# A change to a kernel

A Trainium2 kernel in raw Bass. Each change is traced through the code before it is run; then its result is given, and at the end why.

## The inputs

From the reference program:

~~~python
kernel_name = 'mk_adaln_d1_jaxref_r8_610ca8'
~~~

The reference program's inputs, by name, type and shape:

~~~text
L0_attn_hidden_states: float32 [1, 1024, 512]
L0_attn_scales_q: float32 [4, 4096]
L0_attn_scales_k: float32 [4, 1024]
L0_attn_scales_v: float32 [4, 1024]
L0_attn_scales_o: float32 [32, 512]
L0_attn_qw_q: int32 [512, 4096]
L0_attn_qw_k: int32 [512, 1024]
L0_attn_qw_v: int32 [512, 1024]
L0_attn_qw_o: int32 [4096, 512]
L0_ffn_W_gate: float16 [1792, 512]
L0_ffn_W_up: float16 [1792, 512]
L0_ffn_W_down: float16 [512, 1792]
L0_c: float32 [1, 512]
L0_wmod: float32 [512, 3072]
~~~

## The kernel

This version passes the check below. Parts that the changes do not touch are left out, as marked.

~~~python
from contextlib import ExitStack
import concourse.bass as bass
from concourse import mybir
ALU = mybir.AluOpType
ACT = mybir.ActivationFunctionType
AX = mybir.AxisListType
F32 = mybir.dt.float32
F32R = mybir.dt.float32r
BF16 = mybir.dt.bfloat16
F16 = mybir.dt.float16
I32 = mybir.dt.int32
P = 128
S, H = 1024, 512
NH, NKV, HD = 32, 8, 128
HPG = NH // NKV
M = 1792
KT = H // P
ST = S // P
QB = 512
NB = S // QB
TPB = QB // P
UNITS = NB * HPG
TILES = UNITS * TPB
JOBS = 2 + 2 * HPG
JWK, JWV, JWQ, JWO = 0, 1, 2, 2 + HPG
SCALE = float(HD) ** -0.5
# ... lines 27 to 30 left out
def f32(ap):
    return ap.bitcast(F32)
# ... lines 33 to 35 left out
    def sbuf(self, name, shape, dt=F32):
        return self.ctx.enter_context(self.nc.sbuf_tensor(name, shape, dt))
    def psum(self, name, shape, dt=F32):
        return self.ctx.enter_context(self.nc.psum_tensor(name, shape, dt))
    def sem(self, name):
        return self.ctx.enter_context(self.nc.semaphore(name))
def normalise_phase(nc, tag, x_dram, x_sb, wmod_dram, c_dram, ident, hT_hi, hT_lo):
    ctx = ExitStack()
    with ctx:
        al = Allocator(nc, ctx)
        sbuf, psum, sem = al.sbuf, al.psum, (lambda n: al.sem(tag + n))
# ... lines 47 to 74 left out
        def _(dve):
# ... lines 76 to 95 left out
            dve.tensor_scalar(scale1[:, :], ps_mod[:, KT:2 * KT], 1.0, None, ALU.add).then_inc(mod_copied, 1)
            for n in range(NB * KT):
# ... lines 98 to 100 left out
                dve.tensor_tensor(hT_lo[:, kt, c], z[:, n % 2, :], f32(hT_hi[:, kt, c]),
                                  ALU.subtract).then_inc(lo_done, 1)
        @block.scalar
        def _(act):
            for b in range(NB):
                half = slice(b * TPB, (b + 1) * TPB)
                act.wait_ge(var_done, b + 1)
                act.activation(std[:, half], std[:, half], ACT.Sqrt).then_inc(std_done, 1)
# ... lines 109 to 111 left out
            for n in range(NB * KT):
                b, kt = n // KT, n % KT
# ... lines 114 to 116 left out
                act.activation(z[:, n % 2, :], ps_t[:, n % 2, :], ACT.Identity, bias=mod[:, kt:kt + 1],
                               scale=scale1[:, kt:kt + 1]).then_inc(modulated, 1)
                act.wait_ge(modulated, n + 1)
                act.copy(hT_hi[:, kt, b * QB:(b + 1) * QB], z[:, n % 2, :]).then_inc(hi_done, 1)
        @block.tensor
        def _(pe):
            pe.wait_ge(silu_done, 1)
            for j in range(2 * KT):
                for kt in range(KT):
                    mm = pe.matmul(ps_mod[:, j:j + 1], wmod[:, kt, j * P:(j + 1) * P], c_silu[:, kt:kt + 1],
                                   start=(kt == 0), stop=(kt == KT - 1))
            mm.then_inc(mod_ready, 1)
            for n in range(NB * KT):
                b, kt = n // KT, n % KT
# ... lines 131 to 134 left out
                for t in range(TPB):
                    mm = pe.transpose(ps_t[:, n % 2, t * P:(t + 1) * P], xn[:, b * TPB + t, kt * P:(kt + 1) * P],
                                      ident[:, :])
                mm.then_inc(turned, 1)
def chunks_of(n):
    b, t = n // (HPG * TPB), n % TPB
    first = n if b == 0 else HPG * TPB + 2 * (n - HPG * TPB)
    width = b * TPB + t + 1
    return [(first + k, TPB * k, min(TPB, width - TPB * k)) for k in range(b + 1)]
CHUNKS = HPG * TPB * 3
def attention_phase(nc, hT_hi, hT_lo, acc, ident, identb, maskb, wjobs, sjobs, cos_dram, sin_dram, r_scratch):
    ctx = ExitStack()
    with ctx:
        al = Allocator(nc, ctx)
        sbuf, psum, sem = al.sbuf, al.psum, al.sem
        cosT, sinT = sbuf("cosT", [P, S]), sbuf("sinT", [P, S])
        kT_hi, kT_lo = sbuf("kT_hi", [P, S], F32R), sbuf("kT_lo", [P, S], F32R)
        v_hi, v_lo = sbuf("v_hi", [P, ST, HD], F32R), sbuf("v_lo", [P, ST, HD], F32R)
        wk_hi, wk_lo = sbuf("wk_hi", [P, KT, HD], F32R), sbuf("wk_lo", [P, KT, HD], F32R)
        wv_hi, wv_lo = sbuf("wv_hi", [P, KT, HD], F32R), sbuf("wv_lo", [P, KT, HD], F32R)
        wq_hi = [sbuf(f"wq_hi{h}", [P, KT, HD], F32R) for h in range(HPG)]
        wq_lo = [sbuf(f"wq_lo{h}", [P, KT, HD], F32R) for h in range(HPG)]
        wo_hi = [sbuf(f"wo_hi{h}", [P, H], F32R) for h in range(HPG)]
        wo_lo = [sbuf(f"wo_lo{h}", [P, H], F32R) for h in range(HPG)]
# ... lines 159 to 167 stand in the diff
        r_spread = sbuf("r_spread", [P, 2, QB])
        neg_max = sbuf("neg_max", [P, 2])
        row_sum = sbuf("row_sum", [P, 2, TPB])
        row_recip = sbuf("row_recip", [P, 2, TPB])
# ... lines 172 to 178 stand in the diff
            sem(n) for n in ("k_proj", "k_swapped", "k_cos", "k_sin", "k_roped", "k_hi_done", "k_lo_done"))
        v_proj, v_copied, v_turned, v_hi_done, v_lo_done = (
            sem(n) for n in ("v_proj", "v_copied", "v_turned", "v_hi_done", "v_lo_done"))
        q_proj, q_swapped, q_cos, q_sin, q_roped, q_hi_done, q_lo_done = (
            sem(n) for n in ("q_proj", "q_swapped", "q_cos", "q_sin", "q_roped", "q_hi_done", "q_lo_done"))
        scores_ready, max_ready, probs_ready = sem("scores_ready"), sem("max_ready"), sem("probs_ready")
        turn_ready, turn_hi, turn_lo = sem("turn_ready"), sem("turn_hi"), sem("turn_lo")
        recip_ready, r_stored, r_loaded = sem("recip_ready"), sem("r_stored"), sem("r_loaded")
        ctx_ready, ctx_scaled, ctx_hi_done, ctx_lo_done = (
# ... lines 188 to 204 stand in the diff
            elif k == JWV:
                hi, lo = wv_hi, wv_lo
            elif k < JWO:
                hi, lo = wq_hi[k - JWQ], wq_lo[k - JWQ]
# ... lines 209 to 444 stand in the diff
                out = SCORES[n % 2]
                if t == 0:
# ... lines 447 to 455 stand in the diff
                for c0 in range(0, width, 512):
# ... lines 457 to 471 stand in the diff
                    mm.then_inc(turn_ready, 1)
            def times_v(g, u, side):
# ... lines 474 to 480 stand in the diff
                for j in range(tiles):
                    at = j + TPB * (1 - b)
                    pe.matmul(CTX[:, c], v_hi[:, j, :], pT_hi[:, at, c], start=(j == 0), stop=False)
                    pe.matmul(CTX[:, c], v_hi[:, j, :], pT_lo[:, at, c], start=False, stop=False)
                    mm = pe.matmul(CTX[:, c], v_lo[:, j, :], pT_hi[:, at, c], start=False, stop=(j == tiles - 1))
                if side == 1:
                    mm.then_inc(ctx_ready, 1)
            def project_out(tt, out):
                q = slice(tt * P, (tt + 1) * P)
                for h in range(HPG):
                    pe.matmul(out, ctx_hi[:, h, q], wo_hi[h][:, :], start=(h == 0), stop=False)
# ... lines 492 to 536 stand in the diff
    with ctx:
        al = Allocator(nc, ctx)
        xin = al.sbuf(tag + "xin", [P, ST, H])
        x_loaded, scaled, added = al.sem(tag + "x_loaded"), al.sem(tag + "scaled"), al.sem(tag + "added")
        block = ctx.enter_context(nc.Block())
        @block.sync
        def _(sp):
            sp.dma_start(xin[:, :, :], x_dram.rearrange("(t p) n -> p t n", p=P)).then_inc(x_loaded, 16)
        @block.vector
        def _(dve):
            for i in range(ST):
                dve.tensor_tensor(acc[:, i, :], acc[:, i, :], gate, ALU.mult).then_inc(scaled, 1)
                if i == 0:
                    dve.wait_ge(x_loaded, 16)
                dve.wait_ge(scaled, i + 1)
                dve.tensor_tensor(acc[:, i, :], acc[:, i, :], xin[:, i, :], ALU.add).then_inc(added, 1)
            dve.wait_ge(added, ST)
def gate_phase(nc, gates, wga_dram, wgb_dram, c_dram):
    ctx = ExitStack()
    with ctx:
# ... lines 557 to 561 left out
        loaded, silu_done, ready, step = (al.sem("g_" + n) for n in ("loaded", "silu_done", "ready", "step"))
        block = ctx.enter_context(nc.Block())
        @block.sync
        def _(sp):
            sp.dma_start(c_col[:, :], c_dram).then_inc(loaded, 16)
            for i, w in enumerate((wga_dram, wgb_dram)):
                sp.dma_start(wgate[:, :, i * H:(i + 1) * H], w.rearrange("(t p) n -> p t n", p=P)).then_inc(loaded, 16)
        @block.scalar
        def _(act):
# ... lines 571 to 573 left out
        def _(pe):
            pe.wait_ge(silu_done, 1)
            for i in range(2):
                for kt in range(KT):
                    mm = pe.matmul(ps_g[:, i, :], c_silu[:, kt:kt + 1].to_broadcast([P, P]),
                                   wgate[:, kt, i * H:(i + 1) * H], start=(kt == 0), stop=(kt == KT - 1))
            mm.then_inc(ready, 1)
        @block.vector
        def _(dve):
            dve.wait_ge(ready, 1)
            dve.tensor_scalar(sign[:, :, :], ps_g[:, :, :], 0.0, 2.0, ALU.is_ge, ALU.mult).then_inc(step, 1)
            dve.tensor_scalar(mag[:, :, :], ps_g[:, :, :], -1.0, None, ALU.mult).then_inc(step, 1)
# ... lines 586 to 590 left out
            dve.scalar_tensor_tensor(out=gates[:, :, :], in0=sign[:, :, :], scalar=-1.0, in1=mag[:, :, :],
                                     op0=ALU.add, op1=ALU.mult).then_inc(step, 1)
            dve.wait_ge(step, 5)
def ffn_phase(nc, hT_hi, hT_lo, x, gate, ffn_dram, out_dram):
    ctx = ExitStack()
    with ctx:
        al = Allocator(nc, ctx)
        sbuf, psum, sem = al.sbuf, al.psum, (lambda n: al.sem("ffn_" + n))
# ... lines 599 to 605 left out
        ps = psum("ffn_ps", [P, 8, 512])
# ... lines 607 to 612 left out
        def over_steps(eng, body, first=0, after=None):
# ... lines 614 to 628 left out
            def body(b, i, s):
                if isinstance(i, int):
                    if b == NB - 1:
                        return
                    i_next = 0
                else:
                    i_next = i + 1
                sp.wait_ge(down_cast, b * MT + i * 2 + s + 1)
                sp.dma_start(raw[:, s, :], ffn_dram[i_next * 2 + s]).then_inc(loaded[s], 16)
# ... lines 638 to 645 left out
            def body(b, i, s):
                m = b * MT + i * 2 + s
                act.wait_ge(gate_up, m + 1)
                act.activation(gated[:, s, :], ps[:, 2 * s, :], ACT.Silu).then_inc(silued, 1)
                act.wait_ge(product, m + 1)
                act.copy(mid_hi[s][:, :], mid[:, s, :]).then_inc(hi_done, 1)
# ... lines 652 to 659 left out
            def body(b, i, s):
                m = b * MT + i * 2 + s
                end = isinstance(i, int) and i == PAIRS - 1 and b == NB - 1
                dve.wait_ge(silued, m + 1)
                dve.tensor_tensor(mid[:, s, :], gated[:, s, :], ps[:, 2 * s + 1, :], ALU.mult).then_inc(product, 1)
                if not end:
                    cast_gu(b * PAIRS + i + 2, s)
                if not (end and s == 1):
                    if not (isinstance(m, int) and m == 0):
                        dve.wait_ge(down, m)
                    cast_down(1 - s)
                dve.wait_ge(hi_done, m + 1)
                dve.tensor_tensor(mid_lo[s][:, :], mid[:, s, :], f32(mid_hi[s][:, :]), ALU.subtract).then_inc(lo_done, 1)
# ... lines 673 to 684 left out
        def _(pe):
            def project(b, i, s):
# ... lines 687 to 697 left out
                mm.then_inc(gate_up, 1)
            def project_down(m, s, first=False, last=False):
# ... lines 700 to 704 left out
                mm.then_inc(down, 1)
            def body(b, i, s):
                project(b, i, s)
                m = b * MT + i * 2 + s
                if isinstance(i, int) and i == 0 and s == 0:
                    return
                first = isinstance(i, int) and i == 0
                if first and b:
                    pe.wait_ge(added, b * TPB)
                project_down(m - 1, 1 - s, first=first)
# ... lines 715 to 717 left out
def build(nc, x, wmod, c, wjobs, sjobs, ffn, cos, sin, ident_dram, masks_dram, r_scratch, out):
    ctx = ExitStack()
    with ctx:
        al = Allocator(nc, ctx)
        hT_hi, hT_lo = al.sbuf("hT_hi", [P, KT, S], F32R), al.sbuf("hT_lo", [P, KT, S], F32R)
        acc = al.sbuf("acc", [P, ST, H])
        ident = al.sbuf("ident", [P, P])
        masks = al.sbuf("masks", [P, 2, P], BF16)
        consts_loaded = al.sem("consts_loaded")
        with nc.Block() as block:
            @block.sync
            def _(sp):
                sp.dma_start(ident[:, :], ident_dram).then_inc(consts_loaded, 16)
                sp.dma_start(masks[:, :, :], masks_dram).then_inc(consts_loaded, 16)
                sp.wait_ge(consts_loaded, 32)
# ... lines 733 to 739 left out
def kernel(L0_attn_hidden_states, L0_attn_scales_q, L0_attn_scales_k, L0_attn_scales_v, L0_attn_scales_o,
# ... lines 741 to 747 left out
    def scale_by_head(s, heads):
        return s.reshape(KT, heads, HD).transpose(1, 0, 2).reshape(heads, H)
    def jobs(k, v, q, o):
        return np.ascontiguousarray(np.concatenate(
            [k[:, None], v[:, None], q.reshape(NKV, HPG, *q.shape[1:]), o.reshape(NKV, HPG, *o.shape[1:])], axis=1))
    def array(a):
        return np.asarray(a)
    wjobs = jobs(by_head(array(L0_attn_qw_k), NKV), by_head(array(L0_attn_qw_v), NKV),
                 by_head(array(L0_attn_qw_q), NH), array(L0_attn_qw_o).reshape(NH, HD, H))
    sjobs = jobs(scale_by_head(array(L0_attn_scales_k), NKV), scale_by_head(array(L0_attn_scales_v), NKV),
                 scale_by_head(array(L0_attn_scales_q), NH), array(L0_attn_scales_o))
    def ffn_side(w):
        return w.reshape(MT, P, KT, P).transpose(0, 3, 2, 1).reshape(MT, P, H)
# ... lines 761 to 768 stand in the diff
    masks = np.zeros((P, 2, P), bf16)
    masks[:, 0] = np.eye(P)
    masks[:, 1] = np.triu(np.full((P, P), 1e37), 1)
    arrays = {"x": array(L0_attn_hidden_states)[0], "wmod": array(L0_wmod), "c": np.ascontiguousarray(array(L0_c).reshape(KT, P).T), "wjobs": wjobs,
              "sjobs": sjobs, "ffn": ffn, "cos": cos, "sin": sin, "ident": np.eye(P, dtype=np.float32), "masks": masks}
    nc = bacc.Bacc("TRN2", target_bir_lowering=False, num_devices=1)
    aps = {n: nc.dram_tensor("in_" + n, a.shape, mybir.dt.from_np(a.dtype), kind="ExternalInput").ap()
           for n, a in arrays.items()}
    r_scratch = nc.dram_tensor("r_scratch", (2, QB), F32, kind="Internal").ap()
    out = nc.dram_tensor("out", (S, H), F32, kind="ExternalOutput").ap()
    build(nc, aps["x"], aps["wmod"], aps["c"], aps["wjobs"], aps["sjobs"], aps["ffn"], aps["cos"], aps["sin"],
          aps["ident"], aps["masks"], r_scratch, out)
    r = run_bass_kernel_spmd(nc, [{"in_" + n: a for n, a in arrays.items()}], core_ids=[0])
    return r.results[0]["out"].reshape(1, S, H)
~~~

## The check

Each version is built for the chip and then run in the instruction-level simulator with its race detector on. The run must end, and the outputs must be finite and agree with the reference within bounds. A version can fail by a data race, a semaphore race, a deadlock, NaN or inf, wrong values, a read of memory that it has not written, or a refusal by the build. The simulator fills memory that was never written with NaN and refuses most reads of bytes that still belong to an earlier tile. The race detector takes semaphore waits and drains, with what follows from them, as order. Queue order serves between TensorE's matmuls and transposes, except in the row-tile case below; on another engine it does not order a compute instruction's write after an earlier compute instruction's read, whatever the distance. It also counts as data races, when nothing orders them, two engines on one PSUM bank and 32-partition quadrant, reads included; two matmuls from different row tiles of one tiling mode into one bank and quadrant; and two Pool instructions in which different Q7 cores both read or both write the same 16 partitions, the cores being counted from each operand's start partition. A wait on an engine's compute instruction covers its earlier compute instructions. Most reads of SBUF or PSUM bytes last written under another tensor's name are refused, padding included.

## Change 1, to the kernel above

~~~diff
--- before.py
+++ after.py
@@ -159,9 +159,12 @@
         w_int, w_scale = sbuf("w_int", [P, 2, H], I32), sbuf("w_scale", [P, 2, H])
         w_full = sbuf("w_full", [P, 2, H])
         qT_hi, qT_lo = sbuf("qT_hi", [P, 2, QB], F32R), sbuf("qT_lo", [P, 2, QB], F32R)
-        swapped, roped, sined = sbuf("swapped", [P, QB]), sbuf("roped", [P, QB]), sbuf("sined", [P, QB])
+        swapped, roped = sbuf("swapped", [P, QB]), sbuf("roped", [P, QB])
+        cosed, sined = sbuf("cosed", [P, QB]), sbuf("sined", [P, QB])
         probs = sbuf("probs", [P, 2, S])
         vT = probs[:, 0, :]
+        roped_k = probs[:, 1, :].rearrange("p (a n) -> p a n", a=NB)
+        sined_k = sbuf("sined_k", [P, QB])
         pT_hi, pT_lo = sbuf("pT_hi", [P, ST, QB], F32R), sbuf("pT_lo", [P, ST, QB], F32R)
         ctx_hi, ctx_lo = sbuf("ctx_hi", [P, HPG, QB], F32R), sbuf("ctx_lo", [P, HPG, QB], F32R)
         ctx_full = sbuf("ctx_full", [P, QB])
@@ -172,7 +175,7 @@
         ps = psum("ps", [P, 8, 512])
         SCORES = [ps[:, 0:2, :].rearrange("p a n -> p (a n)"), ps[:, 2:4, :].rearrange("p a n -> p (a n)")]
         TURN, CTX, PROJ = [ps[:, 4, :], ps[:, 5, :]], ps[:, 6, :], ps[:, 7, :]
-        tables_loaded, zeroed = sem("tables_loaded"), sem("zeroed")
+        tables_loaded = sem("tables_loaded")
         w_loaded = [sem("w_loaded0"), sem("w_loaded1")]
         w_dequant, w_hi_done, w_lo_done = sem("w_dequant"), sem("w_hi_done"), sem("w_lo_done")
         k_proj, k_swapped, k_cos, k_sin, k_roped, k_hi_done, k_lo_done = (
@@ -188,17 +191,42 @@
             sem(n) for n in ("ctx_ready", "ctx_scaled", "ctx_hi_done", "ctx_lo_done"))
         out_ready, out_added = sem("out_ready"), sem("out_added")
         block = ctx.enter_context(nc.Block())
-        def over_groups(eng, body, before=None):
-            if before is not None:
-                before()
-            with eng.Fori(0, NKV - 1) as g:
-                body(g, False)
-            body(NKV - 1, True)
-        def jobs_in(u, last):
-            if u < HPG:
-                return [(JWO + u, False)]
-            todo = {HPG: [JWK, JWV], HPG + 1: [JWQ], HPG + 2: [JWQ + 1], HPG + 3: [JWQ + 2, JWQ + 3]}[u]
-            return [] if last else [(k, True) for k in todo]
+        OUT_AT = (HPG + 1, 0)
+        OUT_SLOTS = ((0, 1), (0, 2), (1, 0), (1, 1))
+        def over_groups(eng, body):
+            body(0, True, False)
+            with eng.Fori(1, NKV - 1) as g:
+                body(g, False, False)
+            body(NKV - 1, False, True)
+        JOBS_IN = ([], [], [JWO], [JWO + 1, JWO + 2], [JWO + 3, JWQ], [JWK, JWQ + 1], [JWV, JWQ + 2], [JWQ + 3])
+        AHEAD = JWO
+        def jobs_in(g, u, last):
+            before = sum(len(x) for x in JOBS_IN[:u])
+            jobs = []
+            for i, k in enumerate(JOBS_IN[u]):
+                if k >= JWO:
+                    jobs.append((g, k, AHEAD + g * JOBS + before + i, (before + i) % 2))
+                elif not last:
+                    jobs.append((g + 1, k, AHEAD + g * JOBS + before + i, (before + i) % 2))
+            return jobs
+        def all_jobs(g, last):
+            return [j for u in range(UNITS) for j in jobs_in(g, u, last)]
+        def out_tile(g, u, t, first):
+            for b, start in enumerate(OUT_AT):
+                if (u - start, t) in OUT_SLOTS and not (b == 1 and first):
+                    i = OUT_SLOTS.index((u - start, t))
+                    return b, i, g * ST + i - (TPB if b == 1 else 0)
+            return None
+        def q_quarters(u, t, last):
+            if last and u + 2 >= UNITS:
+                return []
+            if u in OUT_AT:
+                return {3: [0, 1, 2, 3]}.get(t, [])
+            if u - 1 in OUT_AT:
+                return {2: [0, 1], 3: [2, 3]}.get(t, [])
+            return {1: [0], 2: [1, 2], 3: [3]}.get(t, [])
+        def ctx_split_slot(u):
+            return (u + 2, 2) if u == HPG else (u + 2, 0)
         def w_parts(k):
             if k == JWK:
                 hi, lo = wk_hi, wk_lo
@@ -209,236 +237,283 @@
             else:
                 return wo_hi[k - JWO][:, :], wo_lo[k - JWO][:, :]
             return hi[:, :, :].rearrange("p t n -> p (t n)"), lo[:, :, :].rearrange("p t n -> p (t n)")
+        def turned_parts(n, j0, nj):
+            b, t = n // (HPG * TPB), n % TPB
+            at = j0 + TPB * (1 - b)
+            return pT_hi[:, at:at + nj, t * P:(t + 1) * P], pT_lo[:, at:at + nj, t * P:(t + 1) * P]
+        def chunk(bank, nj):
+            return TURN[bank][:, 0:nj * P].rearrange("p (j q) -> p j q", q=P)
+        KEYS, VALUES = [ps[:, 0, :], ps[:, 1, :]], [ps[:, 2, :], ps[:, 3, :]]
+        VTURN = ps[:, 4:6, :].rearrange("p a n -> p (a n)")
         @block.sync
         def _(sp):
-            def load_job(g, k):
-                slot = k % 2
+            def load_job(g, k, slot):
                 sp.dma_start(w_int[:, slot, :], wjobs[g, k]).then_inc(w_loaded[slot], 16)
                 sp.dma_start(w_scale[:, slot, :], sjobs[g, k].partition_broadcast(P)).then_inc(w_loaded[slot], 16)
-            def before():
-                load_job(0, 0)
-                load_job(0, 1)
-                sp.dma_start(cosT[:, :], cos_dram).then_inc(tables_loaded, 16)
-                sp.dma_start(sinT[:, :], sin_dram).then_inc(tables_loaded, 16)
-                for k in range(2, JWO + 2):
-                    sp.wait_ge(w_dequant, k - 1)
-                    load_job(0, k)
-            def spread_recip(g, u):
+            def spread_recip(g, u, loads):
                 sp.wait_ge(recip_ready, g * UNITS + u + 1)
                 sp.dma_start(r_scratch[u % 2].rearrange("(t p) -> p t", p=P), row_recip[:, u % 2, :],
                              allow_slow_non_contiguous=True).then_inc(r_stored, 16)
+                for job in loads:
+                    load_job(*job)
                 sp.wait_ge(r_stored, (g * UNITS + u + 1) * 16)
                 sp.dma_start(r_spread[:, u % 2, :], r_scratch[u % 2].partition_broadcast(P)).then_inc(r_loaded, 16)
-            def body(g, last):
+            for k in range(AHEAD):
+                if k >= 2:
+                    sp.wait_ge(w_dequant, k - 1)
+                load_job(0, k, k % 2)
+                if k == 1:
+                    sp.dma_start(cosT[:, :], cos_dram).then_inc(tables_loaded, 16)
+                    sp.dma_start(sinT[:, :], sin_dram).then_inc(tables_loaded, 16)
+            for g, k, number, slot in all_jobs(0, False)[:2]:
+                sp.wait_ge(w_dequant, number - 1)
+                load_job(g, k, slot)
+            def body(g, first, last):
+                jobs = [(x[0], x[1]) for x in all_jobs(g, last)[2:]]
+                if not last:
+                    jobs += [(g + 1, JWO), (g + 1, JWO + 1)]
                 for u in range(UNITS):
-                    if u:
-                        spread_recip(g, u - 1)
-                    for k, nxt in jobs_in(u, last):
-                        ahead = k + 2 + JOBS * nxt
-                        if last and ahead >= JOBS:
-                            continue
-                        sp.wait_ge(w_dequant, (g + nxt) * JOBS + k + 1)
-                        load_job(g + ahead // JOBS, ahead % JOBS)
-                spread_recip(g, UNITS - 1)
-            over_groups(sp, body, before)
+                    done = jobs_in(g, u, last)
+                    loads = [(*jobs.pop(0), x[3]) for x in done if jobs]
+                    spread_recip(g, u, loads)
+            over_groups(sp, body)
         @block.gpsimd
         def _(pool):
             pool.memset(f32(pT_hi[:, 5, 0:P]), 0.0)
             pool.memset(f32(pT_lo[:, 5, 0:P]), 0.0)
             pool.memset(f32(pT_hi[:, 7, 2 * P:3 * P]), 0.0)
-            pool.memset(f32(pT_lo[:, 7, 2 * P:3 * P]), 0.0).then_inc(zeroed, 1)
+            pool.memset(f32(pT_lo[:, 7, 2 * P:3 * P]), 0.0).then_inc(ctx_lo_done, 1)
+            def w_lo(number, k, slot):
+                hi, lo = w_parts(k)
+                pool.wait_ge(w_hi_done, number + 1)
+                pool.tensor_tensor(lo, w_full[:, slot, :], f32(hi), ALU.subtract).then_inc(w_lo_done, 1)
+            def q_add(unit):
+                pool.wait_ge(q_sin, unit + 1)
+                pool.tensor_tensor(roped[:, :], cosed[:, :], sined[:, :], ALU.add).then_inc(q_roped, 1)
+            def ctx_lo_part(g, u):
+                pool.wait_ge(ctx_hi_done, g * UNITS + u + 1)
+                pool.tensor_tensor(ctx_lo[:, u % HPG, :], ctx_full[:, :], f32(ctx_hi[:, u % HPG, :]),
+                                   ALU.subtract).then_inc(ctx_lo_done, 1)
+            for k in range(AHEAD):
+                w_lo(k, k, k % 2)
+            q_add(0)
+            def body(g, first, last):
+                for u in range(UNITS):
+                    if not (last and u == UNITS - 1):
+                        if not (isinstance(g, int) and g == 0 and u == 0):
+                            pool.wait_ge(q_lo_done, g * UNITS + u + 1)
+                        else:
+                            pool.wait_ge(q_lo_done, 1)
+                        q_add(g * UNITS + u + 1)
+                    for t in (0, 2):
+                        for w in range(UNITS):
+                            if ctx_split_slot(w) == (u, t):
+                                ctx_lo_part(g, w)
+                        if t == 0:
+                            for _, k, number, slot in jobs_in(g, u, last):
+                                w_lo(number, k, slot)
+                ctx_lo_part(g, UNITS - 2)
+                ctx_lo_part(g, UNITS - 1)
+            over_groups(pool, body)
         @block.scalar
         def _(act):
-            def w_hi(count, k):
-                act.wait_ge(w_dequant, count)
-                act.copy(w_parts(k)[0], w_full[:, k % 2, :]).then_inc(w_hi_done, 1)
+            def w_hi(number, k, slot):
+                act.wait_ge(w_dequant, number + 1)
+                act.copy(w_parts(k)[0], w_full[:, slot, :]).then_inc(w_hi_done, 1)
             def swap_halves(src):
                 act.copy(swapped[0:64, :], src[64:128, :])
                 return act.copy(swapped[64:128, :], src[0:64, :])
-            def q_hi(g, u):
-                act.wait_ge(q_roped, g * UNITS + u + 1)
+            def q_swap(unit, src):
+                act.wait_ge(q_proj, unit + 1)
+                swap_halves(src).then_inc(q_swapped, 1)
+            def q_hi(unit, u):
+                act.wait_ge(q_roped, unit + 1)
                 act.copy(qT_hi[:, u % 2, :], roped[:, :]).then_inc(q_hi_done, 1)
-            def q_swap(g, u, src):
-                act.wait_ge(q_proj, g * UNITS + u + 1)
-                swap_halves(src).then_inc(q_swapped, 1)
             def turn(g, n):
                 for c, j0, nj in chunks_of(n):
-                    b, t = n // (HPG * TPB), n % TPB
-                    j0 += TPB * (1 - b)
                     act.wait_ge(turn_ready, g * CHUNKS + c + 1)
-                    act.copy(pT_hi[:, j0:j0 + nj, t * P:(t + 1) * P],
-                             TURN[c % 2][:, 0:nj * P].rearrange("p (j q) -> p j q", q=P)).then_inc(turn_hi, 1)
-            def ctx_part(g, u):
+                    act.copy(turned_parts(n, j0, nj)[0], chunk(c % 2, nj)).then_inc(turn_hi, 1)
+            def ctx_hi_part(g, u):
                 act.wait_ge(ctx_scaled, g * UNITS + u + 1)
                 act.copy(ctx_hi[:, u % HPG, :], ctx_full[:, :]).then_inc(ctx_hi_done, 1)
-            def before():
-                for k in range(JWO):
-                    w_hi(k + 1, k)
-            def body(g, last):
-                for half in range(NB):
-                    act.wait_ge(k_proj, g * NB + half + 1)
-                    if half:
-                        act.wait_ge(k_sin, g * NB + half)
-                    swap_halves(TURN[half]).then_inc(k_swapped, 1)
-                    act.wait_ge(v_proj, g * NB + half + 1)
-                    act.copy(vT[:, half * QB:(half + 1) * QB], (CTX, PROJ)[half]).then_inc(v_copied, 1)
-                    act.wait_ge(k_roped, g * NB + half + 1)
-                    act.copy(kT_hi[:, half * QB:(half + 1) * QB], roped[:, :]).then_inc(k_hi_done, 1)
-                q_swap(g, 0, SCORES[0][:, 0:QB])
+            def k_swap(g, half):
+                act.wait_ge(k_proj, g * NB + half + 1)
+                if half:
+                    act.wait_ge(k_sin, g * NB + half)
+                swap_halves(KEYS[half]).then_inc(k_swapped, 1)
+            def k_hi(g, half):
+                act.wait_ge(k_roped, g * NB + half + 1)
+                act.copy(kT_hi[:, half * QB:(half + 1) * QB], roped_k[:, half, :]).then_inc(k_hi_done, 1)
+            def v_copy(g, half):
+                act.wait_ge(v_proj, g * NB + half + 1)
+                act.copy(vT[:, half * QB:(half + 1) * QB], VALUES[half]).then_inc(v_copied, 1)
+            def v_hi_part(g):
                 act.wait_ge(v_turned, g + 1)
-                act.copy(v_hi[:, :, :].rearrange("p t d -> p (t d)"), SCORES[1]).then_inc(v_hi_done, 1)
-                q_hi(g, 0)
+                act.copy(v_hi[:, :, :].rearrange("p t d -> p (t d)"), VTURN).then_inc(v_hi_done, 1)
+            for k in range(AHEAD):
+                w_hi(k, k, k % 2)
+            k_swap(0, 0)
+            k_hi(0, 0)
+            k_swap(0, 1)
+            k_hi(0, 1)
+            v_copy(0, 0)
+            v_copy(0, 1)
+            q_swap(0, CTX)
+            v_hi_part(0)
+            q_hi(0, 0)
+            def body(g, first, last):
                 for n in range(TILES):
                     u, t = n // TPB, n % TPB
-                    b = u // HPG
-                    width = (b * TPB + t + 1) * P
-                    jobs = jobs_in(u, last)
+                    width = (u // HPG * TPB + t + 1) * P
                     act.wait_ge(max_ready, g * TILES + n + 1)
                     act.activation(probs[:, n % 2, 0:width], SCORES[n % 2][:, 0:width], ACT.Exp,
                                    bias=neg_max[:, n % 2:n % 2 + 1], scale=-1.0,
                                    accum_out=row_sum[:, u % 2, t:t + 1]).then_inc(probs_ready, 1)
+                    more = not (last and u == UNITS - 1)
+                    if t == 0 and more:
+                        q_swap(g * UNITS + u + 1, PROJ)
+                    for w in range(UNITS):
+                        if ctx_split_slot(w) == (u, t):
+                            ctx_hi_part(g, w)
+                    if t == 1 and more:
+                        q_hi(g * UNITS + u + 1, u + 1)
+                    jobs = jobs_in(g, u, last)
+                    if 2 <= t < 2 + len(jobs):
+                        _, k, number, slot = jobs[t - 2]
+                        w_hi(number, k, slot)
                     if n:
                         turn(g, n - 1)
-                    if t == 1 and u + 1 < UNITS:
-                        q_swap(g, u + 1, PROJ)
-                    if t == 2 and u + 1 < UNITS:
-                        q_hi(g, u + 1)
-                    if t == 3 and u:
-                        ctx_part(g, u - 1)
-                    if 1 <= t <= len(jobs):
-                        k, nxt = jobs[t - 1]
-                        w_hi((g + nxt) * JOBS + k + 1, k)
+                ctx_hi_part(g, UNITS - 2)
+                if not last:
+                    k_swap(g + 1, 0)
+                    k_swap(g + 1, 1)
+                    k_hi(g + 1, 0)
+                    k_hi(g + 1, 1)
                 turn(g, TILES - 1)
-                ctx_part(g, UNITS - 1)
-            over_groups(act, body, before)
+                if not last:
+                    v_copy(g + 1, 0)
+                    v_copy(g + 1, 1)
+                ctx_hi_part(g, UNITS - 1)
+                if not last:
+                    v_hi_part(g + 1)
+            over_groups(act, body)
         @block.vector
         def _(dve):
-            def dequant(g, k):
-                slot = k % 2
-                dve.wait_ge(w_loaded[slot], (g * (JOBS // 2) + k // 2 + 1) * 32)
-                if not (isinstance(g, int) and g == 0 and k < 2):
-                    dve.wait_ge(w_lo_done, g * JOBS + k - 1)
+            def dequant(g, k, number, slot, count):
+                dve.wait_ge(w_loaded[slot], count * 32)
+                if not (isinstance(number, int) and number < 2):
+                    dve.wait_ge(w_lo_done, number - 1)
                 dve.scalar_tensor_tensor(out=w_full[:, slot, :], in0=w_int[:, slot, :], scalar=-ZERO,
                                          in1=w_scale[:, slot, :], op0=ALU.add, op1=ALU.mult).then_inc(w_dequant, 1)
-            def w_lo(count, k):
-                hi, lo = w_parts(k)
-                dve.wait_ge(w_hi_done, count)
-                dve.tensor_tensor(lo, w_full[:, k % 2, :], f32(hi), ALU.subtract).then_inc(w_lo_done, 1)
-            def rope(src, cols, factor, i, swap_done, cos_done, sin_done, rope_done, roped_read):
-                c = slice(cols * QB, (cols + 1) * QB)
-                dve.wait_ge(roped_read[0], roped_read[1])
-                dve.wait_ge(swap_done, i)
-                dve.scalar_tensor_tensor(out=roped[:, :], in0=src, scalar=factor, in1=cosT[:, c],
-                                         op0=ALU.mult, op1=ALU.mult).then_inc(cos_done, 1)
-                dve.scalar_tensor_tensor(out=sined[:, :], in0=swapped[:, :], scalar=factor, in1=sinT[:, c],
-                                         op0=ALU.mult, op1=ALU.mult).then_inc(sin_done, 1)
-                dve.wait_ge(sin_done, i)
-                dve.wait_ge(cos_done, i)
-                dve.tensor_tensor(roped[:, :], roped[:, :], sined[:, :], ALU.add).then_inc(rope_done, 1)
-            def q_rope(g, u, src):
-                dve.wait_ge(q_proj, g * UNITS + u + 1)
-                done = (q_lo_done, g * UNITS + u) if u else (k_lo_done, (g + 1) * NB)
-                rope(src, u // HPG, -SCALE, g * UNITS + u + 1, q_swapped, q_cos, q_sin, q_roped, done)
-            def q_lo(g, u):
-                dve.wait_ge(q_hi_done, g * UNITS + u + 1)
+            def q_rope(unit, u, src, first=False):
+                c = slice(u // HPG * QB, (u // HPG + 1) * QB)
+                dve.wait_ge(q_swapped, unit + 1)
+                if not first:
+                    dve.wait_ge(q_roped, unit)
+                dve.scalar_tensor_tensor(out=cosed[:, :], in0=src, scalar=-SCALE, in1=cosT[:, c],
+                                         op0=ALU.mult, op1=ALU.mult).then_inc(q_cos, 1)
+                dve.scalar_tensor_tensor(out=sined[:, :], in0=swapped[:, :], scalar=-SCALE, in1=sinT[:, c],
+                                         op0=ALU.mult, op1=ALU.mult).then_inc(q_sin, 1)
+            def q_lo_part(unit, u):
+                dve.wait_ge(q_hi_done, unit + 1)
                 dve.tensor_tensor(qT_lo[:, u % 2, :], roped[:, :], f32(qT_hi[:, u % 2, :]),
                                   ALU.subtract).then_inc(q_lo_done, 1)
+            def k_rope(g, half):
+                c = slice(half * QB, (half + 1) * QB)
+                i = g * NB + half + 1
+                dve.wait_ge(k_swapped, i)
+                dve.tensor_tensor(roped_k[:, half, :], KEYS[half], cosT[:, c], ALU.mult).then_inc(k_cos, 1)
+                dve.tensor_tensor(sined_k[:, :], swapped[:, :], sinT[:, c], ALU.mult).then_inc(k_sin, 1)
+                dve.wait_ge(k_cos, i)
+                dve.wait_ge(k_sin, i)
+                dve.tensor_tensor(roped_k[:, half, :], roped_k[:, half, :], sined_k[:, :], ALU.add).then_inc(k_roped, 1)
+                dve.wait_ge(k_roped, i)
+            def k_lo_part(g, half):
+                c = slice(half * QB, (half + 1) * QB)
+                dve.wait_ge(k_hi_done, g * NB + half + 1)
+                dve.tensor_tensor(kT_lo[:, c], roped_k[:, half, :], f32(kT_hi[:, c]), ALU.subtract).then_inc(k_lo_done, 1)
+            def v_lo_part(g):
+                dve.wait_ge(v_hi_done, g + 1)
+                dve.tensor_tensor(v_lo[:, :, :].rearrange("p t d -> p (t d)"), VTURN,
+                                  f32(v_hi[:, :, :].rearrange("p t d -> p (t d)")), ALU.subtract).then_inc(v_lo_done, 1)
             def turn(g, n):
                 for c, j0, nj in chunks_of(n):
-                    b, t = n // (HPG * TPB), n % TPB
-                    j0 += TPB * (1 - b)
+                    hi, lo = turned_parts(n, j0, nj)
                     dve.wait_ge(turn_hi, g * CHUNKS + c + 1)
-                    dve.tensor_tensor(pT_lo[:, j0:j0 + nj, t * P:(t + 1) * P],
-                                      TURN[c % 2][:, 0:nj * P].rearrange("p (j q) -> p j q", q=P),
-                                      f32(pT_hi[:, j0:j0 + nj, t * P:(t + 1) * P]), ALU.subtract)\
-                        .then_inc(turn_lo, 1)
+                    dve.tensor_tensor(lo, chunk(c % 2, nj), f32(hi), ALU.subtract).then_inc(turn_lo, 1)
             def recip(g, u):
                 dve.wait_ge(probs_ready, g * TILES + (u + 1) * TPB)
                 dve.reciprocal(row_recip[:, u % 2, :], row_sum[:, u % 2, :]).then_inc(recip_ready, 1)
             def ctx_scale(g, u):
                 dve.wait_ge(ctx_ready, g * UNITS + u + 1)
                 dve.wait_ge(r_loaded, (g * UNITS + u + 1) * 16)
+                dve.wait_ge(ctx_lo_done, g * UNITS + u + 1)
                 dve.tensor_tensor(ctx_full[:, :], CTX, r_spread[:, u % 2, :], ALU.mult).then_inc(ctx_scaled, 1)
-            def ctx_part(g, u):
-                dve.wait_ge(ctx_hi_done, g * UNITS + u + 1)
-                dve.tensor_tensor(ctx_lo[:, u % HPG, :], ctx_full[:, :], f32(ctx_hi[:, u % HPG, :]),
-                                  ALU.subtract).then_inc(ctx_lo_done, 1)
-            def out_add(g, i, src):
-                dve.wait_ge(out_ready, g * ST + i + 1)
-                dve.tensor_tensor(acc[:, i, :], src, acc[:, i, :], ALU.add).then_inc(out_added, 1)
-            def before():
-                dve.memset(acc[:, :, :], 0.0).then_inc(out_added, 1)
-                dve.wait_ge(out_added, 1)
-                dequant(0, 0)
-                for k in range(JWO):
-                    if k + 1 < JWO:
-                        dequant(0, k + 1)
-                    w_lo(k + 1, k)
-                dve.wait_ge(tables_loaded, 32)
-            def body(g, last):
-                for half in range(NB):
-                    dve.wait_ge(k_proj, g * NB + half + 1)
-                    if half:
-                        done = (k_lo_done, g * NB + half)
-                    else:
-                        done = (w_lo_done, g * JOBS + JWO)
-                    rope(TURN[half], half, 1.0, g * NB + half + 1, k_swapped, k_cos, k_sin, k_roped, done)
-                    dve.wait_ge(k_hi_done, g * NB + half + 1)
-                    c = slice(half * QB, (half + 1) * QB)
-                    dve.tensor_tensor(kT_lo[:, c], roped[:, :], f32(kT_hi[:, c]), ALU.subtract).then_inc(k_lo_done, 1)
-                q_rope(g, 0, SCORES[0][:, 0:QB])
-                dve.wait_ge(v_hi_done, g + 1)
-                dve.tensor_tensor(v_lo[:, :, :].rearrange("p t d -> p (t d)"), SCORES[1],
-                                  f32(v_hi[:, :, :].rearrange("p t d -> p (t d)")),
-                                  ALU.subtract).then_inc(v_lo_done, 1)
-                q_lo(g, 0)
+            def out_add(number, tile, src):
+                dve.wait_ge(out_ready, number + 1)
+                dve.tensor_tensor(acc[:, tile, :], src, acc[:, tile, :], ALU.add).then_inc(out_added, 1)
+            dve.memset(acc[:, :, :], 0.0).then_inc(out_added, 1)
+            dve.wait_ge(out_added, 1)
+            for k in range(AHEAD):
+                dequant(0, k, k, k % 2, k // 2 + 1)
+            dve.wait_ge(tables_loaded, 32)
+            for half in range(NB):
+                k_rope(0, half)
+                k_lo_part(0, half)
+            q_rope(0, 0, CTX, first=True)
+            v_lo_part(0)
+            q_lo_part(0, 0)
+            def body(g, first, last):
+                pending = None
                 for n in range(TILES):
                     u, t = n // TPB, n % TPB
-                    b = u // HPG
-                    width = (b * TPB + t + 1) * P
-                    jobs = jobs_in(u, last)
+                    width = (u // HPG * TPB + t + 1) * P
+                    more = not (last and u == UNITS - 1)
+                    if t == 0 and u:
+                        recip(g, u - 1)
                     dve.wait_ge(scores_ready, g * TILES + n + 1)
                     dve.tensor_reduce(neg_max[:, n % 2:n % 2 + 1], SCORES[n % 2][:, 0:width], AX.X,
                                       ALU.min).then_inc(max_ready, 1)
+                    if pending is not None:
+                        b, i, number = pending
+                        out_add(number, b * TPB + i, PROJ)
+                    pending = out_tile(g, u, t, first)
+                    if t == 0 and more:
+                        q_rope(g * UNITS + u + 1, (u + 1) % UNITS, PROJ)
+                    if t == 2 and more:
+                        q_lo_part(g * UNITS + u + 1, u + 1)
+                    jobs = jobs_in(g, u, last)
+                    if 1 <= t < 1 + len(jobs):
+                        gj, k, number, slot = jobs[t - 1]
+                        before = sum(len(x) for x in JOBS_IN[:u]) + t - 1
+                        dequant(gj, k, number, slot, AHEAD // 2 + g * (JOBS // 2) + before // 2 + 1)
+                    if t == 3 and u:
+                        ctx_scale(g, u - 1)
                     if n:
                         turn(g, n - 1)
-                    if t == 0 and u:
-                        recip(g, u - 1)
-                    if u == HPG + 1 and t == 0:
-                        for i in range(TPB):
-                            out_add(g, i, (CTX, PROJ)[i % 2])
-                    if t == 1 and u + 1 < UNITS:
-                        q_rope(g, u + 1, PROJ)
-                    if t == 2 and u + 1 < UNITS:
-                        q_lo(g, u + 1)
-                    if t == 2 and u:
-                        ctx_scale(g, u - 1)
-                    if t == 3 and u:
-                        ctx_part(g, u - 1)
-                    if t < len(jobs):
-                        dequant(g + jobs[t][1], jobs[t][0])
-                    if 2 <= t < 2 + len(jobs):
-                        k, nxt = jobs[t - 2]
-                        w_lo((g + nxt) * JOBS + k + 1, k)
+                recip(g, UNITS - 1)
+                if not last:
+                    k_rope(g + 1, 0)
+                    k_rope(g + 1, 1)
+                    k_lo_part(g + 1, 0)
+                    k_lo_part(g + 1, 1)
                 turn(g, TILES - 1)
-                recip(g, UNITS - 1)
                 ctx_scale(g, UNITS - 1)
-                ctx_part(g, UNITS - 1)
-                for i in range(TPB):
-                    out_add(g, TPB + i, ps[:, i, :])
-            over_groups(dve, body, before)
+                if not last:
+                    v_lo_part(g + 1)
+                else:
+                    for i in range(TPB):
+                        out_add(NKV * ST - TPB + i, TPB + i, ps[:, i, :])
+            over_groups(dve, body)
         @block.tensor
         def _(pe):
-            def projected(out, w_hi, w_lo, b):
+            def projected(out, w_hi, w_lo, b, tiles=range(KT)):
                 c = slice(b * QB, (b + 1) * QB)
-                for kt in range(KT):
+                for kt in tiles:
                     pe.matmul(out, w_hi[:, kt, :], hT_hi[:, kt, c], start=(kt == 0), stop=False)
                     pe.matmul(out, w_hi[:, kt, :], hT_lo[:, kt, c], start=False, stop=False)
                     mm = pe.matmul(out, w_lo[:, kt, :], hT_hi[:, kt, c], start=False, stop=(kt == KT - 1))
                 return mm
-            def project_q(g, u, out):
-                h = u % HPG
-                projected(out, wq_hi[h], wq_lo[h], u // HPG).then_inc(q_proj, 1)
             def scores(g, n):
                 u, t = n // TPB, n % TPB
                 i = (u // HPG) * TPB + t
@@ -447,9 +522,7 @@
                     pe.wait_ge(q_lo_done, g * UNITS + u + 1)
                 if n == 0:
                     pe.wait_ge(k_lo_done, (g + 1) * NB)
-                elif n == 1:
-                    pe.wait_ge(v_lo_done, g + 1)
-                else:
+                elif n >= 2:
                     pe.wait_ge(probs_ready, g * TILES + n - 1)
                 width = (i + 1) * P
                 q = slice(t * P, (t + 1) * P)
@@ -457,15 +530,15 @@
                     c = slice(c0, c0 + max(NSMALL, min(512, width - c0)))
                     pe.matmul(out[:, c], qT_hi[:, u % 2, q], kT_hi[:, c], start=True, stop=False)
                     pe.matmul(out[:, c], qT_hi[:, u % 2, q], kT_lo[:, c], start=False, stop=False)
-                    diagonal = c0 + 512 >= width
-                    mm = pe.matmul(out[:, c], qT_lo[:, u % 2, q], kT_hi[:, c], start=False, stop=not diagonal)
-                mm = pe.matmul(out[:, i * P:(i + 1) * P], identb[:, :], maskb[:, :], start=False, stop=True)
-                mm.then_inc(scores_ready, 1)
+                    pe.matmul(out[:, c], qT_lo[:, u % 2, q], kT_hi[:, c], start=False, stop=(c0 + 512 < width))
+                pe.matmul(out[:, i * P:(i + 1) * P], identb, maskb, start=False, stop=True).then_inc(scores_ready, 1)
             def turn(g, n):
                 pe.wait_ge(probs_ready, g * TILES + n + 1)
                 for c, j0, nj in chunks_of(n):
                     if c >= 2:
                         pe.wait_ge(turn_lo, g * CHUNKS + c - 1)
+                    else:
+                        pe.wait_ge(v_lo_done, g + 1)
                     for j in range(nj):
                         mm = pe.transpose(TURN[c % 2][:, j * P:(j + 1) * P],
                                           probs[:, n % 2, (j0 + j) * P:(j0 + j + 1) * P], ident[:, :])
@@ -474,7 +547,7 @@
                 b = u // HPG
                 last_chunk = chunks_of(u * TPB + 2 * side + 1)[-1][0]
                 pe.wait_ge(turn_lo, g * CHUNKS + last_chunk + 1)
-                if side == 0 and u:
+                if side == 0 and not (isinstance(g, int) and g == 0 and u == 0):
                     pe.wait_ge(ctx_scaled, g * UNITS + u)
                 c = slice(side * 2 * P, (side + 1) * 2 * P)
                 tiles = b * TPB + 2 * side + 2
@@ -492,45 +565,81 @@
                     pe.matmul(out, ctx_hi[:, h, q], wo_lo[h][:, :], start=False, stop=False)
                     mm = pe.matmul(out, ctx_lo[:, h, q], wo_hi[h][:, :], start=False, stop=(h == HPG - 1))
                 mm.then_inc(out_ready, 1)
-            def body(g, last):
-                pe.wait_ge(w_lo_done, g * JOBS + JWO)
+            def keys(g):
                 for half in range(NB):
-                    projected(TURN[half], wk_hi, wk_lo, half).then_inc(k_proj, 1)
+                    projected(KEYS[half], wk_hi, wk_lo, half).then_inc(k_proj, 1)
+            def values(g):
                 for half in range(NB):
-                    projected((CTX, PROJ)[half], wv_hi, wv_lo, half).then_inc(v_proj, 1)
-                pe.wait_ge(out_added, g * ST + 1)
-                project_q(g, 0, SCORES[0][:, 0:QB])
+                    projected(VALUES[half], wv_hi, wv_lo, half).then_inc(v_proj, 1)
+            def turn_values(g):
                 pe.wait_ge(v_copied, (g + 1) * NB)
                 for j in range(ST):
-                    mm = pe.transpose(SCORES[1][:, j * P:(j + 1) * P], vT[:, j * P:(j + 1) * P], ident[:, :])
+                    mm = pe.transpose(VTURN[:, j * P:(j + 1) * P], vT[:, j * P:(j + 1) * P], ident[:, :])
                 mm.then_inc(v_turned, 1)
-                scores(g, 0)
+            pe.wait_ge(ctx_lo_done, 1)
+            pe.wait_ge(w_lo_done, 1)
+            keys(0)
+            pe.wait_ge(w_lo_done, 2)
+            values(0)
+            pe.wait_ge(w_lo_done, 3)
+            projected(CTX, wq_hi[0], wq_lo[0], 0).then_inc(q_proj, 1)
+            pe.wait_ge(w_lo_done, 4)
+            projected(PROJ, wq_hi[1], wq_lo[1], 0).then_inc(q_proj, 1)
+            turn_values(0)
+            pe.wait_ge(w_lo_done, AHEAD)
+            scores(0, 0)
+            def body(g, first, last):
                 for n in range(TILES):
                     u, t = n // TPB, n % TPB
                     if n + 1 < TILES:
                         scores(g, n + 1)
-                    if u == HPG and t == 3:
-                        pe.wait_ge(ctx_lo_done, g * UNITS + HPG)
-                        project_out(0, CTX)
-                        project_out(1, PROJ)
-                    if u == HPG + 1 and t == 0:
-                        pe.wait_ge(out_added, g * ST + 2)
-                        project_out(2, CTX)
-                        pe.wait_ge(out_added, g * ST + 3)
-                        project_out(3, PROJ)
-                    if t == 0 and u + 1 < UNITS:
-                        if u == HPG + 1:
-                            pe.wait_ge(out_added, g * ST + 1 + TPB)
-                        project_q(g, u + 1, PROJ)
+                    elif not last:
+                        pe.wait_ge(probs_ready, g * TILES + n)
+                        keys(g + 1)
                     if u and t < 2:
                         times_v(g, u - 1, t)
+                    tile = out_tile(g, u, t, first)
+                    if tile is not None:
+                        b, i, number = tile
+                        if i == 0:
+                            pe.wait_ge(ctx_lo_done, 1 + (g * UNITS + HPG if b == 0 else g * UNITS))
+                            pe.wait_ge(q_cos, g * UNITS + u + 2)
+                        elif i == 2:
+                            pe.wait_ge(q_cos, g * UNITS + u + 2)
+                        else:
+                            pe.wait_ge(out_added, 1 + number)
+                        project_out(i, PROJ)
+                    quarters = q_quarters(u, t, last)
+                    if quarters:
+                        if quarters[0] == 0:
+                            w = (u + 2) % UNITS
+                            behind = [x for x in range(u * TPB, n) if out_tile(g, x // TPB, x % TPB, first)]
+                            if behind:
+                                x = behind[-1]
+                                pe.wait_ge(out_added, 2 + out_tile(g, x // TPB, x % TPB, first)[2])
+                            else:
+                                pe.wait_ge(q_cos, g * UNITS + u + 2)
+                            if u + 2 >= UNITS:
+                                k = JWQ + w % HPG
+                                number = [x[2] for x in all_jobs(g, last) if x[1] == k][0]
+                                pe.wait_ge(w_lo_done, number + 1)
+                        mm = projected(PROJ, wq_hi[w % HPG], wq_lo[w % HPG], w // HPG, quarters)
+                        if quarters[-1] == KT - 1:
+                            mm.then_inc(q_proj, 1)
                     turn(g, n)
+                if not last:
+                    pe.wait_ge(probs_ready, (g + 1) * TILES)
+                    values(g + 1)
                 times_v(g, UNITS - 1, 0)
                 times_v(g, UNITS - 1, 1)
-                pe.wait_ge(ctx_lo_done, (g + 1) * UNITS)
-                for i in range(TPB):
-                    project_out(i, ps[:, i, :])
-            pe.wait_ge(zeroed, 1)
+                if not last:
+                    pe.wait_ge(turn_lo, (g + 1) * CHUNKS)
+                    turn_values(g + 1)
+                    scores(g + 1, 0)
+                else:
+                    pe.wait_ge(ctx_lo_done, 1 + NKV * UNITS)
+                    for i in range(TPB):
+                        project_out(i, ps[:, i, :])
             over_groups(pe, body)
 def residual_phase(nc, tag, acc, gate, x_dram):
     ctx = ExitStack()
@@ -761,8 +870,8 @@
     ffn = np.ascontiguousarray(np.concatenate(
         [ffn_side(array(L0_ffn_W_gate)), ffn_side(array(L0_ffn_W_up)),
          array(L0_ffn_W_down).T.reshape(MT, P, H)], axis=2))
-    inv_freq = (np.float32(1.0) / np.float32(10000.0) ** (np.arange(0, HD, 2, dtype=np.float32) / np.float32(HD)))
-    angle = np.arange(S, dtype=np.float32)[:, None] * inv_freq.astype(np.float32)
+    inv_freq = np.float32(1.0) / (10000.0 ** (np.arange(0, HD, 2) / HD)).astype(np.float32)
+    angle = (np.arange(S, dtype=np.float32)[:, None] * inv_freq).astype(np.float64)
     cos = np.ascontiguousarray(np.concatenate([np.cos(angle), np.cos(angle)], axis=1).T.astype(np.float32))
     sin = np.ascontiguousarray(np.concatenate([-np.sin(angle), np.sin(angle)], axis=1).T.astype(np.float32))
     bf16 = mybir.dt.np(BF16)
~~~

### Trace

1. The diff by hunk.
 - Allocation: adds `cosed` and `sined_k`, and makes `roped_k` a view of `probs[:, 1, :]`, split into two halves of 512 columns. `vT` stays on `probs[:, 0, :]`.
 - Semaphores: `zeroed` goes, and `ctx_lo_done` takes its first count.
 - Schedule helpers: `over_groups` peels groups 0 and 7. New are `JOBS_IN`, `out_tile`, `q_quarters` and `ctx_split_slot`.
 - Banks: KEYS on 0 and 1, VALUES on 2 and 3, VTURN on 4 and 5, CTX 6, PROJ 7.
 - sync: weight loads now follow `JOBS_IN`. Pool: takes over w_lo, q_add and ctx_lo.
 - scalar, vector, tensor: the next group's key and value work moves into the tail of the present group.
 - Host: cos and sin tables computed with float64 steps.

2. Do the job counts close? `JOBS_IN` lengths are 0, 0, 1, 2, 2, 2, 2, 1, which sum to 10. JOBS is 2 + 2*4 = 10. AHEAD is 6, so group 0's first in-loop job has number 6 and slot 0, and the startup's last, k = 5, used slot 1. Both 6 and 10 are even, so slots alternate across groups. The DVE count is `AHEAD // 2 + g * (JOBS // 2) + before // 2 + 1`; for number 6 it is 3 + 0 + 0 + 1 = 4 loads of slot 0, which follows the three of startup. These close.

3. Can startup hang? The PE waits for `ctx_lo_done` 1, given by Pool's fourth memset. `w_lo_done` 1 needs sync loads, `dequant`, `w_hi`, then Pool `w_lo`; `dequant` number 2 waits for `w_lo_done` 1, which needs only job 0. Sync's load of job 2 waits for `w_dequant` 1. The chain runs forward through job 5. Pool then reaches `q_add(0)`, which needs `q_sin` 1, from DVE after the keys. No cycle appears.

4. The q path: `cosed` and `sined` are written by DVE after `q_roped` reaches `unit`, so Pool has finished reading them. Pool waits for `q_sin`, and a wait on one DVE instruction covers the earlier `q_cos` one. `roped` is rewritten only after `q_lo_done`, and DVE's `q_lo_part` itself followed `q_hi_done`, so both readers are finished. Is `swapped` safe against the next `q_swap`? ScalarE has passed `q_hi` for the unit before, whose `q_roped` follows Pool's `q_sin` wait. Closed.

5. PSUM for the early keys: after `scores(g, 31)` went out at n = 30, the trip n = 31 does `pe.wait_ge(probs_ready, g * TILES + n)`, that is 31 for g = 0. Tile 30 used SCORES[0], banks 0 and 1, and its Exp is finished, so KEYS may overwrite them. Tile 31 sits in banks 2 and 3. The `values` call waits for `probs_ready` 32, which frees those. DVE reads KEYS[half] only after `k_swapped` for that half, so ScalarE and DVE do not share its bank at once. Closed.

6. Now the new aliases on `probs`. `vT` occupies slot 0, last used by tile 30. Its writer is ScalarE's `v_copy(g + 1, ...)`, placed after `turn(g, TILES - 1)`. That turn waits for `turn_ready` of chunk 94 and up, which PE reaches after tile 30's transposes. So slot 0 is ordered.

7. `roped_k` occupies slot 1, and tile 31 has 31 % 2 = 1. Who still reads slot 1? Tile 31: u = 7, t = 3, width (4 + 3 + 1) * 128 = 1024, so Exp fills all of `probs[:, 1, 0:1024]`. PE reads it in `turn(g, 31)` by `probs[:, n % 2, (j0 + j) * P:(j0 + j + 1) * P]`, for j 0 to 7. `chunks_of(31)` gives first = 16 + 2 * 15 = 46 for b = 1 if HPG * TPB = 16 and n - 16 = 15, so the chunks are 46 and 47, and CHUNKS = 48.

8. PE order in trip n = 31 of group 0: `keys(1)`; no `times_v` as t = 3; `out_tile(0, 7, 3, True)` is None as 7 - 5 = 2 is not in OUT_SLOTS; then q quarter [3]; then `turn(g, 31)`. Thus `k_proj` is incremented before any transpose of tile 31 is issued.

9. DVE's tail in group 0: after the loop, whose last act is `turn(g, 30)` (chunks 44 and 45), it runs `recip(g, 7)`, which waits for `probs_ready` 32, then `k_rope(1, 0)`. That waits for `k_swapped` 3 and at once writes `roped_k[:, 0, :]`, bytes of `probs[:, 1, 0:512]`. `k_rope(1, 1)` writes columns 512 to 1023. DVE's own `turn(g, TILES - 1)`, which would carry the wait on `turn_hi`, comes only after both.

10. Does anything on the path to `k_swapped` order tile 31's transposes first? `k_swap(1, 0)` on ScalarE waits for `k_proj` 3. That increment is on the last key matmul of half 0, which precedes the transposes on the PE queue; it covers earlier PE work, not later. ScalarE before it has done Exp 31, `turn(g, 30)` and `ctx_hi_part(g, 6)`. The last is fed by `ctx_scaled` 7, and so by `ctx_ready` from `times_v(g, 6, 1)` at t = 1. None of these follows tile 31's transposes. ScalarE's `turn(g, 31)` stands behind `k_swap` and `k_hi`.

11. Could the PE side hold it the other way? The transposes of chunk 46 wait for `probs_ready` 32 and `turn_lo` 45; chunk 47 waits for `turn_lo` 46. Chunk 46's `turn_lo`, the 47th, comes from DVE's turn after `k_rope`, but the wait for 46 is met by chunk 45, done in DVE's `turn(g, 30)`. So neither transpose chunk waits for the key writes, and neither is waited for by them. PE reads of `probs[:, 1, :]` and DVE writes of the same bytes have no order. As the Trainium skill (architecture page) states, engines run in parallel and meet only through semaphores.

12. Is group 0 special? The tail is under `if not last`, so it happens at the end of groups 0 to 6. In startup no Exp has yet used slot 1, so `roped_k` is harmless there. The first later Exp into slot 1 follows `max_ready`, scores and `k_lo_done`, so that side is ordered.

13. Remaining places, briefly. `ctx_full` is rewritten after `ctx_lo_done` reaches unit + 1, counting the memset, so the earlier Pool part is finished. The output tiles in PROJ wait for `q_cos` or `out_added`. The growth is two 2 KiB tiles.

14. Weighing: startup and the loop trips trace cleanly as far as printed. At the end of the first group DVE overwrites slot 1 of `probs` with roped keys while PE's transposes of tile 31 still have to read it. The missing order does not depend on the schedule, so the race detector should report it; spoiled probabilities would be the consequence, met later. The forecast is a data race on `probs[:, 1, :]`.

Verdict before the run: it fails with a data race (chance of passing: 4 in 100).

### Result

The version failed with a data race.

~~~text
RaceCondition: Single-core race (core 0)
WRITE(ctx_hi) without proper synchronization with prior op READ(ctx_hi) which is PE instruction #648, but this WRITE is only synchronized with PE instructions through #622.
Prior Instruction I-3738 :  PE Matmult out=[dt.float32@ps_set+3584:[[4096, 128], [1, 512]]] in=[dt.float32r@wo_lo0_set:[[512, 128], [1, 512]], dt.float32r@ctx_hi_set+384:[[2048, 128], [1, 128]]] start_tensor_calc=False stop_tensor_calc=False tile_size=(128, 128) tile_position=(0, 0) 
Current Instruction I-1023 : ACT TensorCopy wait:S[ctx_scaled]>=5 out=[dt.float32r@ctx_hi_set:[[2048, 128], [1, 512]]] in=[dt.float32@ctx_full_set:[[512, 128], [1, 512]]]  update:S[ctx_hi_done]++1
~~~

## Trying a fix

The write is ScalarE's `ctx_hi_part(0, 4)`: `ctx_scaled` 5, `ctx_hi[:, 0, :]`. The read, at offset 384 with output at 3584 in bank 7, is `project_out(3, PROJ)`. `OUT_SLOTS` puts it in trip 25, but `scores(g, 26)` goes out first in that trip. Exp 26 therefore does not cover it; `ctx_scaled` 5 comes from DVE's trip 23. The line at fault is `return (u + 2, 2) if u == HPG else (u + 2, 0)`, used without an `out_ready` wait. Four output tiles per half make the needed count `g * ST + TPB`; a wait keeps the schedule, and Pool's `ctx_lo` write follows through `ctx_hi_done`. The same slip, a write only behind earlier PE work, stands in steps 8 to 11: `k_rope` needs tile 31's `turn_ready`, `(g + 1) * CHUNKS`.

~~~diff
--- before.py
+++ after.py
@@ -335,4 +335,6 @@
                     act.copy(turned_parts(n, j0, nj)[0], chunk(c % 2, nj)).then_inc(turn_hi, 1)
             def ctx_hi_part(g, u):
+                if u == HPG:
+                    act.wait_ge(out_ready, g * ST + TPB)
                 act.wait_ge(ctx_scaled, g * UNITS + u + 1)
                 act.copy(ctx_hi[:, u % HPG, :], ctx_full[:, :]).then_inc(ctx_hi_done, 1)
@@ -494,4 +496,5 @@
                 recip(g, UNITS - 1)
                 if not last:
+                    dve.wait_ge(turn_ready, (g + 1) * CHUNKS)
                     k_rope(g + 1, 0)
                     k_rope(g + 1, 1)
~~~

Output 3 needs `out_added` 4, which DVE gives in trip 25, so ScalarE's wait in trip 26 closes no cycle. Chunks 46 and 47 need `probs_ready` 32 and at most `turn_lo` 46, both met before DVE's new wait. Counts in later groups are g * 8 + 4 and (g + 1) * 48. No memory is added. The main risk is a further unordered access in the large schedule that these two faults hid, or wrong values from the changed tables. Chance of passing: 84 in 100.

The patched version passed the check.

The run bears out the two waits together: with both in place the check reported no further fault. It does not show that the `turn_ready` wait alone was needed, since the first message named only `ctx_hi`; that hunk rests on the code. The patched version was not run on a chip. It cures the fault and keeps the schedule, giving up the overlap of ScalarE's copy with `project_out(3, PROJ)` and of DVE's key roping with tile 31's transposes.

## Why change 1 failed

The deciding rule is that a wait on a PE compute instruction covers PE's earlier compute work and nothing issued after it. It comes from the check's statement on waits and the architecture page: engines meet only through semaphores, and unsynced access is a real hazard.

In the earlier kernel all four projections were issued by trip 20 and the copy came at trip 23, behind scores issued later. Its keys were roped in `roped`, which PE never reads. With the change, a chip could project unit 4's context in place of unit 0's (not run).

The trace in hindsight. The outcome was right, but the cause forecast is not the one that the message reports. Steps 7 to 11 decided for `roped_k` over `probs[:, 1, :]`, but the message names `ctx_hi`, met at trip 26 of group 0, before that tail. Step 13 checked `ctx_full` and left out the readers of `ctx_hi`.

Step 14, "startup and the loop trips trace cleanly as far as printed", is false for the loop trips: ScalarE in trip 26 overwrites what the `project_out` of trip 25 reads.

Step 6, "chunk 94 and up", is false for group 0: tile 31's chunks are 46 and 47, so ScalarE waits for `turn_ready` 47 and 48 there. Its conclusion survives.

The traced second race stands by the code, though no run confirms or refutes it: the first stopped at `ctx_hi`, and the patched version orders both places.

To carry over. When a change moves PE's reads of a reused buffer, or the writes to it, find the buffer's last reader on PE, and check that the writer's waits reach that reader or compute work issued after it, not only work issued ahead of it.
